# A change to a kernel

A Trainium2 kernel in Tile for eight cores. Each change is traced through the code before it is run; then its result is given, and at the end why.

## The inputs

From the reference program:

~~~python
kernel_name = 'mk_prb_d2_jaxref_r8_00fd4c'
~~~

The reference program's inputs, by name, type and shape, before any split over the cores:

~~~text
L0_attn_query: bfloat16 [2, 512, 256]
L0_attn_w_q: bfloat16 [256, 2048]
L0_attn_b_q: bfloat16 [2048]
L0_attn_w_k: bfloat16 [256, 2048]
L0_attn_b_k: bfloat16 [2048]
L0_attn_w_v: bfloat16 [256, 2048]
L0_attn_b_v: bfloat16 [2048]
L0_attn_w_o: bfloat16 [2048, 256]
L0_attn_b_o: bfloat16 [256]
L0_ffn_sim_matrix: bfloat16 [256, 32]
L0_ffn_gates: bfloat16 [32]
L0_ffn_w_q: bfloat16 [32, 64, 256]
L0_ffn_w_k: bfloat16 [32, 64, 256]
L0_ffn_w_v: bfloat16 [32, 64, 256]
L0_ffn_o_weights: bfloat16 [32, 64, 256]
L1_attn_Wq: bfloat16 [256, 256]
L1_attn_bq: bfloat16 [256]
L1_attn_Wk: bfloat16 [256, 256]
L1_attn_bk: bfloat16 [256]
L1_attn_Wv: bfloat16 [256, 256]
L1_attn_bv: bfloat16 [256]
L1_attn_Wo: bfloat16 [256, 256]
L1_attn_bo: bfloat16 [256]
L1_ffn_gate_weight: bfloat16 [8, 256]
L1_ffn_gate_up_proj: bfloat16 [8, 1024, 256]
L1_ffn_down_proj: bfloat16 [8, 256, 512]
~~~

## The kernel

This version passes the check below. Parts that the changes do not touch are left out, as marked.

~~~python
import math
from contextlib import ExitStack
import ml_dtypes
import numpy as np
import concourse.bass as bass
import concourse.tile as tile
from concourse import mybir
from concourse.libnrt import (
    PhysicalAddress,
    get_dma_mask_from_physical,
    logical_to_physical_core_id,
)
BF = mybir.dt.bfloat16
F32 = mybir.dt.float32
U32 = mybir.dt.uint32
POOL = mybir.EngineType.Pool
ALU = mybir.AluOpType
ACTF = mybir.ActivationFunctionType
AX = mybir.AxisListType
NEG = -1e30
C8 = ("core_a", "core_b", "hbm")
C4 = ("core_b", "hbm")
# ... lines 23 to 35 left out
def _peers(arm):
    base = arm.logical - arm.logical % 8
    res = []
    for r in range(8):
        ph = logical_to_physical_core_id(base + r, arm.node_id_4)
        res.append((PhysicalAddress.from_phys(ph), get_dma_mask_from_physical(arm.pa.phys, ph)))
    return res
def _pick(masks, per):
    taken = 0
    res = [0] * len(masks)
    for k in sorted(range(len(masks)), key=lambda i: bin(masks[i]).count("1")):
        free = [e for e in range(16) if (masks[k] >> e) & 1 and not (taken >> e) & 1][:per]
        assert len(free) == per, (masks, per)
        res[k] = sum(1 << e for e in free)
        taken |= res[k]
    return res
def _consts():
# ... lines 53 to 56 left out
    id32 = (p[:, None] % 32 == np.arange(32)[None, :]).astype(np.float32)
# ... lines 58 to 63 left out
    iota8 = np.tile(np.arange(8, dtype=np.float32)[None, :], (128, 1))
# ... lines 65 to 84 left out
    for r in range(4):
        for n in range(4):
            pos = 128 * n + 32 * r + np.arange(32) - 511
            a = -256.0 * ((-pos) // 256)
            krow[0:3, n // 2, r, :, n % 2, :] = a
            krow[3:6, n // 2, r, :, n % 2, :] = pos - a
    qk = np.stack([qrow.reshape(6, 2048), krow.reshape(6, 2048)], axis=1).astype(ml_dtypes.bfloat16)
    return cb, cf, maske, qk
def kernel(tc, ins, outs):
    nc = tc.nc
    PE, ACT, DVE, GP, SP = nc.tensor, nc.scalar, nc.vector, nc.gpsimd, nc.sync
    ET = mybir.EngineType
    I = ins
# ... lines 98 to 105 left out
    with (
        tc.sbuf_pool(name="sb", bufs=1) as sb,
        tc.sbuf_pool(name="wk", bufs=3) as wk,
        tc.psum_pool(name="psA", bufs=4) as psA,
        tc.psum_pool(name="psB", bufs=2) as psB,
        tc.psum_pool(name="psC", bufs=2) as psC,
        tc.manual_schedule(engines={ET.PE, ET.Activation, ET.DVE, ET.Pool, ET.SP}),
    ):
        def T(shape, dt, name):
            return sb.tile(shape, dt, name=name)
        def two(shape, dt, name):
            return [T(shape, dt, name + "ab"[k]) for k in range(2)]
        recv1 = two([128, 2, 256], BF, "recv1")
        XT = two([128, 8, 2, 64], BF, "XT")
        recvK = two([70, 4, 4, 64], BF, "recvK")
        recvV = two([128, 2, 256], BF, "recvV")
        recv3 = two([128, 4, 256], BF, "recv3")
        recv4 = two([64, 8, 256], BF, "recv4")
        xt = T([128, 4, 256], BF, "xt")
        xr = x[0].rearrange("(n p) c -> p n c", p=128)
# ... lines 126 to 131 left out
        wsb = {}
        for nm in ("q", "k", "v"):
            wsb[nm] = T([128, 2, 512], BF, "w" + nm)
        SP.dma_start(out=wsb["q"][:], in_=I["L0_attn_w_q"].rearrange("(a p) f -> p a f", p=128))
        ACT.dma_start(out=wsb["k"][:], in_=I["L0_attn_w_k"].rearrange("(a p) f -> p a f", p=128))
# ... lines 137 to 143 left out
        gatb = T([128, 32], BF, "gatb")
        SP.dma_start(out=gatb[:], in_=I["L0_ffn_gates"].rearrange("(o e) -> o e", o=1).to_broadcast([128, 32]))
        wo = T([128, 4, 256], BF, "wo")
        SP.dma_start(out=wo[:], in_=I["L0_attn_w_o"].rearrange("(h p) f -> p h f", p=128))
# ... lines 148 to 167 left out
        for t, nm in ((w1k, "Wk"), (w1v, "Wv"), (w1q, "Wq")):
# ... lines 169 to 171 left out
        for k, nm in enumerate(("bq", "bk", "bv")):
# ... lines 173 to 176 left out
        qkv = qk_d[:, 0, :].rearrange("p (g n c) -> p g n c", g=4, n=4)
# ... lines 178 to 186 left out
        id32 = cb[:, 320:352]
        hmk = cb[:, 352:416]
# ... lines 189 to 210 left out
        def ln0_stats(hf):
            for t in (2 * hf, 2 * hf + 1):
                st = wk.tile([128, 6], F32, name="bnst")
                DVE.bn_stats(out=st[:], in_=xt[:, t, :])
                DVE.bn_aggr(out=mv0[:, t, :], in_=st[:])
            ve = T([128, 2], F32, "ve0%d" % hf)
            DVE.tensor_scalar(out=ve[:], in0=mv0[:, 2 * hf:2 * hf + 2, 1], scalar1=1e-5, scalar2=None, op0=ALU.add)
            GP.tensor_tensor(out=rs0[:, 2 * hf:2 * hf + 2], in0=ve[:], in1=mh[:], op=ALU.pow)
        def ln0_norm(hf):
            for t in (2 * hf, 2 * hf + 1):
                DVE.tensor_scalar(out=xnb[:, t, :], in0=xt[:, t, :], scalar1=mv0[:, t, 0:1], scalar2=rs0[:, t:t + 1], op0=ALU.subtract, op1=ALU.mult)
        def ln0_T(hf):
            pt = psB.tile([128, 2, 256], BF, name="tpb", tag="b")
            for a in range(2):
                for t in range(2):
                    PE.transpose(pt[:, a, t * 128:(t + 1) * 128], xnb[:, 2 * hf + t, a * 128:(a + 1) * 128], ident)
            DVE.tensor_copy(out=xnT[:, :, 256 * hf:256 * hf + 256], in_=pt[:])
        bT = T([128, 12], F32, "bT")
        bqs = T([128, 4], F32, "bqs")
        def bias0():
            pb = psC.tile([128, 12], BF, name="pbias", tag="c")
            PE.transpose(pb[:], brow[:], ident[0:12, 0:12])
            DVE.tensor_copy(out=bT[:], in_=pb[:])
            DVE.tensor_scalar(out=bqs[:], in0=bT[:, 0:4], scalar1=SC0, scalar2=None, op0=ALU.mult)
        qT = T([128, 4, 512], BF, "qT")
        kT = T([128, 4, 512], BF, "kT")
        vv = T([128, 4, 512], BF, "vv")
        def qk_proj(h, hf):
            c0 = 256 * hf
            pq = psA.tile([128, 512], F32, name="pq", tag="a")
            for k, nm in enumerate("qk"):
                for a in range(2):
                    PE.matmul(pq[:, 256 * k:256 * k + 256], lhsT=wsb[nm][:, a, h * 128:(h + 1) * 128], rhs=xnT[:, a, c0:c0 + 256], start=a == 0, stop=a == 1)
            ACT.activation(out=qT[:, h, c0:c0 + 256], in_=pq[:, 0:256], func=ACTF.Identity, bias=bqs[:, h:h + 1], scale=SC0)
            ACT.activation(out=kT[:, h, c0:c0 + 256], in_=pq[:, 256:512], func=ACTF.Identity, bias=bT[:, 4 + h:5 + h])
        def v_proj(t):
            pv = psA.tile([128, 512], F32, name="pv", tag="a")
            for a in range(2):
                PE.matmul(pv[:], lhsT=xnT[:, a, t * 128:(t + 1) * 128], rhs=wsb["v"][:, a, :], start=a == 0, stop=a == 1)
            DVE.tensor_copy(out=vv[:, t, :], in_=pv[:])
        OT = two([128, 4, 256], BF, "OT")
        class Unit:
            def mx(self):
                self.nm = wk.tile([128, 1], F32, name="nm", bufs=6)
                DVE.tensor_reduce(out=self.nm[:], in_=self.S[:, 0:self.N], axis=AX.X, op=ALU.max, negate=True)
            def e(self):
                N = self.N
                self.P = wk.tile([128, 512], BF, name="P", bufs=5)
                rsum = wk.tile([128, 1], F32, name="rsum", bufs=6)
                ACT.activation(out=self.P[:, 0:N], in_=self.S[:, 0:N], func=ACTF.Exp, bias=self.nm[:], accum_out=rsum[:])
                self.rr = wk.tile([128, 1], F32, name="rr", bufs=8)
                DVE.reciprocal(out=self.rr[:], in_=rsum[:])
                if self.dc is not None:
                    self.D = wk.tile([128, 32], BF, name="D", bufs=5)
                    DVE.tensor_scalar(out=self.D[:], in0=self.dc, scalar1=self.rr[:], scalar2=None, op0=ALU.mult)
            def evac(self, pp, eng):
                N = self.N
                self.PT = wk.tile([128, 512], BF, name="PT", bufs=4)
                if eng:
                    ACT.copy(out=self.PT[:, 0:N], in_=pp[:, 0:N])
                else:
                    DVE.tensor_copy(out=self.PT[:, 0:N], in_=pp[:, 0:N])
        pos = {}
        class U0(Unit):
            def __init__(self, h, n):
                self.h, self.n, self.N, self.dc = h, n, 128 * (n + 1), None
            def s(self):
                h, n, N = self.h, self.n, self.N
                self.S = psA.tile([128, 512], F32, name="S", tag="a")
                PE.matmul(self.S[:, 0:N], lhsT=qT[:, h, n * 128:(n + 1) * 128], rhs=kT[:, h, 0:N], start=True, stop=True)
                PE.matmul(self.S[:, N - 128:N], lhsT=ident, rhs=maskd, start=False, stop=True, skip_group_check=True)
                self.mx()
            def t(self):
                pp = psB.tile([128, 512], BF, name="pp", tag="b")
                for kb in range(self.n + 1):
                    PE.transpose(pp[:, kb * 128:(kb + 1) * 128], self.P[:, kb * 128:(kb + 1) * 128], ident)
                self.evac(pp, 0)
            def p(self):
                h, n = self.h, self.n
                n2 = n % 2
                if n2 == 0:
                    pos[0] = psC.tile([128, 2, 128], F32, name="po", tag="c")
                    pos[1] = []
                po = pos[0]
                pos[1].append(self.rr)
                for kb in range(n + 1):
                    PE.matmul(po[:, n2, :], lhsT=self.PT[:, kb * 128:(kb + 1) * 128], rhs=vv[:, kb, h * 128:(h + 1) * 128], start=kb == 0, stop=kb == n)
                if n2:
                    self.O = wk.tile([128, 2, 128], BF, name="On", bufs=3)
                    for k in range(2):
                        ACT.activation(out=self.O[:, k, :], in_=po[:, k, :], func=ACTF.Copy, scale=pos[1][k][:])
            def q(self):
                h, n = self.h, self.n
                if n % 2:
                    pt = psB.tile([128, 2, 128], BF, name="pot", tag="b")
                    for k in range(2):
                        PE.transpose(pt[:, k, :], self.O[:, k, :], ident)
                    dst = OT[n // 2][:, h, :].rearrange("p (j n i) -> p n j i", n=2, j=4)
                    src = pt[:].rearrange("p n (j i) -> p n j i", j=4)
                    DVE.tensor_scalar(out=dst, in0=src, scalar1=bT[:, 8 + h:9 + h], scalar2=None, op0=ALU.add)
        wvd = T([128, 2, 64], BF, "wvd")
        wodT = T([128, 2, 64], BF, "wodT")
        wod = T([64, 256], BF, "wod")
        cT = T([64, 128], BF, "cT")
        def gating():
# ... lines 316 to 318 left out
            mr = T([128, 4], F32, "mr")
            DVE.tensor_tensor(out=mr[:], in0=rs0[:], in1=mv0[:, :, 0], op=ALU.mult)
            mrp = T([128, 4, 2], BF, "mrp")
            DVE.tensor_copy(out=mrp[:, :, 0], in_=mr[:])
            DVE.tensor_tensor(out=mrp[:, :, 1], in0=mr[:], in1=mrp[:, :, 0], op=ALU.subtract)
            ps = psC.tile([128, 3, 2], F32, name="psr", tag="c")
# ... lines 325 to 327 left out
            for t in range(4):
                PE.matmul(ps[:, 2, :], lhsT=onesb[:], rhs=mrp[:, t, :], start=t == 0, stop=t == 3)
            yield
            sm = T([128, 2, 33], F32, "sm")
            simf = T([128, 2, 32], F32, "simf")
            GP.tensor_copy(out=simf[:], in_=simb[:])
            DVE.tensor_tensor(out=sm[:, :, 0:32], in0=simb[:], in1=simb[:], op=ALU.mult)
            s3 = T([128, 3], F32, "s3")
            DVE.tensor_reduce(out=s3[:], in_=ps[:], axis=AX.X, op=ALU.add)
            sr = T([128, 2], F32, "sr")
            DVE.tensor_scalar(out=sr[:], in0=s3[:, 0:2], scalar1=s3[:, 2:3], scalar2=None, op0=ALU.subtract)
            DVE.tensor_tensor(out=sm[:, :, 32], in0=sr[:], in1=sr[:], op=ALU.mult)
            srb = T([128, 2, 128], F32, "srb")
            for a in range(2):
                DVE.tensor_scalar(out=srb[:, a, :], in0=onesf[:], scalar1=sr[:, a:a + 1], scalar2=None, op0=ALU.mult)
            pn = psC.tile([128, 72], F32, name="pn", tag="c")
# ... lines 344 to 359 left out
            pr = psC.tile([128, 33], F32, name="prn", tag="c")
# ... lines 361 to 406 left out
            R = T([128, 4], BF, "R")
            DVE.tensor_scalar(out=R[:], in0=rm, scalar1=ec[:], scalar2=None, op0=ALU.mult)
            yield
            for src, dst in ((fv, wvd), (fo, wodT)):
                pw = psC.tile([128, 2, 16, 4], F32, name="pw", tag="c")
# ... lines 412 to 416 left out
            pz = psC.tile([64, 256], BF, name="pz", tag="c")
# ... lines 418 to 426 left out
            pc = psC.tile([64, 128], F32, name="pc", tag="c")
            for a in range(2):
                PE.matmul(pc[:], lhsT=wvd[:, a, :], rhs=xoT[:, a, :, :].rearrange("p n i -> p (n i)"), start=a == 0, stop=a == 1)
            DVE.tensor_copy(out=cT[:], in_=pc[:])
            yield
        guT = T([128, 2, 1024], BF, "guT")
        dpT = T([128, 4, 256], BF, "dpT")
        gwT = T([128, 2, 8], BF, "gwT")
        bT1 = T([64, 12], F32, "bT1")
        def ffn_prep():
            pgw = psC.tile([128, 32], BF, name="pgw", tag="c")
# ... lines 438 to 440 left out
            DVE.tensor_copy(out=gwT[:].rearrange("p a e -> p (a e)"), in_=pgw[:, 0:16])
            DVE.tensor_copy(out=bT1[:], in_=pgw[0:64, 16:28])
            yield
            for a in range(2):
                for hh in range(2):
                    pt = psC.tile([128, 512], BF, name="ptw", tag="c")
                    for t in range(4):
                        PE.transpose(pt[:, t * 128:(t + 1) * 128], gu[:, 4 * hh + t, a * 128:(a + 1) * 128], ident)
                    DVE.tensor_copy(out=guT[:, a, 512 * hh:512 * hh + 512], in_=pt[:])
                    yield
            for t2 in range(2):
                pt = psC.tile([128, 2, 256], BF, name="ptw", tag="c")
                for t in range(2):
                    for a in range(2):
                        PE.transpose(pt[:, t, a * 128:(a + 1) * 128], dpw[:, a, (2 * t2 + t) * 128:(2 * t2 + t + 1) * 128], ident)
                ACT.activation(out=dpT[:, 2 * t2:2 * t2 + 2, :], in_=pt[:], func=ACTF.Copy, scale=0.5)
                yield
        part = two([128, 2, 256], BF, "part")
        xT1 = two([128, 2, 64], BF, "xT1")
        K1 = two([64, 4, 64], BF, "K1")
        V1 = two([64, 256], BF, "V1")
        ysend = two([128, 4, 256], BF, "ysend")
        fin = two([64, 256], BF, "fin")
        x1 = two([64, 256], F32, "x1")
        OTc = two([64, 4, 64], BF, "OTc")
        Dw = two([128, 4, 64], BF, "Dw")
        cc = s1 = s2 = skv = s3 = s4 = None
        stack = ExitStack()
        def open_collective():
            nonlocal cc, s1, s2, skv, s3, s4
            GP.memset(recv4[0][:], 0)
            GP.memset(recv4[1][:], 0)
            cc = stack.enter_context(tc.collective(
                replica_groups=[list(range(8))],
                shared_outs=[t[:] for t in (*recv1, *XT, *recvK, *recvV, *recv3, *recv4)],
                sems=10,
            ))
            s1, s2, skv, s3, s4 = (cc.sems[2 * k:2 * k + 2] for k in range(5))
        def arms():
            for arm in tc.SwitchCoreId([POOL], n=256):
                yield arm.logical % 8, _peers(arm)
        def xfer(peer, mask, sem, pieces):
            d = lambda ap: bass.Dst(ap, rid=peer.rid, pnc=peer.pnc, write_sem=sem.sem)
            if len(pieces) == 1:
                return bass.RemoteDMATransfer(dma_engine_mask=mask, srcs=[pieces[0][0]], dsts=[d(pieces[0][1])], alu_op=0)
            return bass.RemoteDMATransfer(dma_engine_mask=mask, pieces=[([s], [d(t)]) for s, t in pieces], alu_op=0)
        def out_proj(hf):
            pp = psA.tile([128, 2, 256], F32, name="ppart", tag="a")
            for jp in range(2):
                for h in range(4):
                    PE.matmul(pp[:, jp, :], lhsT=OT[hf][:, h, jp * 128:(jp + 1) * 128], rhs=wo[:, h, :], start=h == 0, stop=h == 3)
            ACT.copy(out=part[hf][:], in_=pp[:])
            for me, pr in arms():
                b, m = me - me % 4, me % 4
                ms = _pick([pr[b + k][1] for k in range(4)], 4)
                cc.remote_dma_fused([
                    xfer(pr[b + k][0], ms[k], s1[hf],
                         [(part[hf][64 * (k % 2):64 * (k % 2) + 64, k // 2, :], recv1[hf][64 * (m % 2):64 * (m % 2) + 64, m // 2, :])])
                    for k in range(4)])
            cc.wait_inc(s1[hf], 16, acquire=[recv1[hf][:]])
        def token_chain(hf):
            px = psC.tile([64, 256], F32, name="px", tag="c")
            PE.matmul(px[:], lhsT=onesb[0:1, 0:64], rhs=bo[:, 0, :], start=True, stop=False)
            PE.matmul(px[:], lhsT=cT[:, 64 * hf:64 * hf + 64], rhs=wod[:], start=False, stop=False)
            for r in range(2):
                PE.matmul(px[:], lhsT=id2, rhs=recv1[hf][:, r, :], start=False, stop=r == 1)
            DVE.tensor_tensor(out=x1[hf][:], in0=px[:], in1=xo[hf][:], op=ALU.add)
            st = wk.tile([64, 6], F32, name="bnst1")
            DVE.bn_stats(out=st[:], in_=x1[hf][:])
            mv = T([64, 2], F32, "mv1%d" % hf)
            DVE.bn_aggr(out=mv[:], in_=st[:])
            ve = T([64, 1], F32, "ve1%d" % hf)
            DVE.tensor_scalar(out=ve[:], in0=mv[:, 1:2], scalar1=1e-5, scalar2=None, op0=ALU.add)
            rs = T([64, 1], F32, "rs1%d" % hf)
            GP.tensor_tensor(out=rs[:], in0=ve[:], in1=mh[0:64, 0:1], op=ALU.pow)
            yield
            xh = wk.tile([64, 256], BF, name="xh", bufs=2)
            DVE.tensor_scalar(out=xh[:], in0=x1[hf][:], scalar1=mv[:, 0:1], scalar2=rs[:], op0=ALU.subtract, op1=ALU.mult)
            pt = psC.tile([128, 2, 64], BF, name="pt1", tag="c")
            for a in range(2):
                PE.transpose(pt[:, a, :], xh[:, a * 128:(a + 1) * 128], ident[0:64, 0:64])
            DVE.tensor_copy(out=xT1[hf][:], in_=pt[:])
            xTd = wk.tile([128, 2, 2, 64], BF, name="xTd", bufs=2)
            ACT.copy(out=xTd[:], in_=pt[:].unsqueeze(2).to_broadcast([128, 2, 2, 64]))
            for me, pr in arms():
                ms = _pick([pr[k][1] for k in range(8)], 2)
                cc.remote_dma_fused([xfer(pr[k][0], ms[k], s2[hf], [(xT1[hf][:], XT[hf][:, me, :, :])]) for k in range(8)])
            cc.wait_inc(s2[hf], 16, acquire=[XT[hf][:]])
            pk = psC.tile([128, 4, 64], F32, name="pk1", tag="c")
# ... lines 530 to 532 left out
            pv = psC.tile([64, 256], F32, name="pv1", tag="c")
            for a in range(2):
                PE.matmul(pv[:], lhsT=xT1[hf][:, a, :], rhs=w1v[:, a, :], start=a == 0, stop=a == 1)
            ACT.copy(out=V1[hf][:], in_=pv[:])
            DVE.tensor_tensor(
                out=K1[hf][:], in0=pk[0:64, :, :], in1=bT1[:, 4:8].unsqueeze(2).to_broadcast([64, 4, 64]), op=ALU.add)
            for me, pr in arms():
                b, m = me - me % 4, me % 4
                ms = _pick([pr[b + k][1] for k in range(4)], 4)
                cc.remote_dma_fused([
                    xfer(pr[b + k][0], ms[k], skv[hf],
                         [(K1[hf][:, :, :], recvK[hf][0:64, m, :, :])]
                         + [(V1[hf][32 * n:32 * n + 32, :], recvV[hf][32 * m:32 * m + 32, n, :]) for n in range(2)])
                    for k in range(4)])
            cc.wait_inc(skv[hf], 16, acquire=[recvK[hf][:], recvV[hf][:]])
            yield
            pq = psC.tile([128, 4, 64], F32, name="pq1", tag="c")
            for g in range(4):
                for a in range(2):
                    PE.matmul(pq[:, g, :], lhsT=w1q[:, a, g * 64:g * 64 + 128], rhs=xT1[hf][:, a, :], start=a == 0, stop=a == 1)
            Q1 = wk.tile([64, 4, 64], BF, name="Q1", bufs=2)
            DVE.tensor_tensor(out=Q1[:], in0=pq[0:64, :, :], in1=bT1[:, 0:4].unsqueeze(2).to_broadcast([64, 4, 64]), op=ALU.add)
            for g in range(4):
                (DVE if g < 2 else GP).tensor_tensor(
                    out=Qz[hf][0:64, g, :].rearrange("p (n h i) -> p n h i", n=2, h=4),
                    in0=Q1[:, g, :].rearrange("p (n i) -> p n i", n=2).unsqueeze(2).to_broadcast([64, 2, 4, 32]),
                    in1=blk4.unsqueeze(1).unsqueeze(3).to_broadcast([64, 2, 4, 32]), op=ALU.mult)
            xf = wk.tile([64, 256], F32, name="xf", bufs=2)
            GP.tensor_scalar(out=xf[:], in0=x1[hf][:], scalar1=mv[:, 0:1], scalar2=rs[:], op0=ALU.subtract, op1=ALU.mult)
            xl = wk.tile([64, 256], BF, name="xl", bufs=2)
            GP.tensor_tensor(out=xl[:], in0=xf[:], in1=xh[:], op=ALU.subtract)
            yield
            yield
            pt2 = psC.tile([128, 2, 64], BF, name="pt2", tag="c")
            for a in range(2):
                PE.transpose(pt2[:, a, :], xl[:, a * 128:(a + 1) * 128], ident[0:64, 0:64])
            xTl = wk.tile([128, 2, 2, 64], BF, name="xTl", bufs=2)
            DVE.tensor_copy(out=xTl[:], in_=pt2[:].unsqueeze(2).to_broadcast([128, 2, 2, 64]))
            yield
            pr_ = psC.tile([128, 8], F32, name="prt", tag="c")
            for k, src in enumerate((xTd, xTl)):
                for a in range(2):
                    PE.matmul(pr_[:], lhsT=src[:, a, :, :].rearrange("p d t -> p (d t)"), rhs=gwT[:, a, :], start=k == 0 and a == 0, stop=k == 1 and a == 1)
# ... lines 576 to 583 left out
            DVE.tensor_copy(out=ixf[:], in_=ix[:, 0:2])
            dl = T([128, 1], F32, nm("dl"))
            DVE.tensor_tensor(out=dl[:], in0=mx[:, 1:2], in1=mx[:, 0:1], op=ALU.subtract)
            e2 = T([128, 1], F32, nm("e2"))
            ACT.activation(out=e2[:], in_=dl[:], func=ACTF.Exp)
            yield
            ww = T([128, 2], F32, nm("ww"))
            d2 = T([128, 1], F32, nm("d2"))
            DVE.tensor_scalar(out=d2[:], in0=e2[:], scalar1=1.0, scalar2=None, op0=ALU.add)
            DVE.reciprocal(out=ww[:, 0:1], in_=d2[:])
            DVE.tensor_tensor(out=ww[:, 1:2], in0=e2[:], in1=ww[:, 0:1], op=ALU.mult)
            o1 = T([128, 4, 2], F32, nm("o1"))
            o1f = o1[:].rearrange("p a b -> p (a b)")
            o2 = T([128, 8], F32, nm("o2"))
            DVE.tensor_scalar(out=o1f, in0=iota8, scalar1=ixf[:, 0:1], scalar2=ww[:, 0:1], op0=ALU.is_equal, op1=ALU.mult)
            DVE.tensor_scalar(out=o2[:], in0=iota8, scalar1=ixf[:, 1:2], scalar2=ww[:, 1:2], op0=ALU.is_equal, op1=ALU.mult)
            DVE.tensor_tensor(out=o1f, in0=o1f, in1=o2[:], op=ALU.add)
            os0 = T([128, 4], F32, nm("os0"))
            DVE.tensor_scalar(out=os0[:], in0=o1[:, :, 0], scalar1=par[:, 0:1], scalar2=None, op0=ALU.mult)
            os1 = T([128, 4], F32, nm("os1"))
            DVE.scalar_tensor_tensor(out=os1[:], in0=o1[:, :, 1], scalar=par[:, 1:2], in1=os0[:], op0=ALU.mult, op1=ALU.add)
            for ep in range(4):
                GP.tensor_scalar(out=Dw[hf][:, ep, :], in0=id2, scalar1=os1[:, ep:ep + 1], scalar2=None, op0=ALU.mult)
            yield
        def ffn1(hf):
            hT = wk.tile([128, 4, 512], BF, name="hT", bufs=2)
            for it in range(4):
                pgt = psA.tile([128, 512], F32, name="pgt", tag="a")
                for a in range(2):
                    PE.matmul(pgt[:], lhsT=guT[:, a, it * 128:(it + 1) * 128], rhs=XT[hf][:, :, a, :], start=a == 0, stop=a == 1)
                put = psA.tile([128, 512], F32, name="put", tag="a")
                for a in range(2):
                    PE.matmul(put[:], lhsT=guT[:, a, 512 + it * 128:512 + (it + 1) * 128], rhs=XT[hf][:, :, a, :], start=a == 0, stop=a == 1)
                th = wk.tile([128, 512], BF, name="th", bufs=3)
                ACT.activation(out=th[:], in_=pgt[:], func=ACTF.Tanh, scale=0.5)
                sg = wk.tile([128, 512], BF, name="sg", bufs=3)
                DVE.scalar_tensor_tensor(out=sg[:], in0=th[:], scalar=1.0, in1=pgt[:], op0=ALU.add, op1=ALU.mult)
                DVE.tensor_tensor(out=hT[:, it, :], in0=put[:], in1=sg[:], op=ALU.mult)
                yield
            for rp in range(2):
                py = psA.tile([128, 2, 256], F32, name="py", tag="a")
                for r in range(2):
                    for it in range(4):
                        PE.matmul(py[:, r, :], lhsT=hT[:, it, (2 * rp + r) * 128:(2 * rp + r + 1) * 128], rhs=dpT[:, it, :], start=it == 0, stop=it == 3)
                ACT.copy(out=ysend[hf][:, 2 * rp:2 * rp + 2, :], in_=py[:])
                if rp == 0:
                    yield
            for me, pr in arms():
                ms = _pick([pr[k][1] for k in range(8)], 2)
# ... lines 633 to 636 left out
            cc.wait_inc(s3[hf], 16, acquire=[recv3[hf][:]])
            yield
        class U1(Unit):
            def q(self):
                pass
            def __init__(self, g, n):
                self.g, self.n, self.N, self.dc = g, n, 128 * (n + 1), id32
            def s(self):
                g, n, N = self.g, self.n, self.N
                hf, n2 = n // 2, n % 2
                self.S = psA.tile([128, 512], F32, name="S1", tag="a")
                for k in range(hf + 1):
                    c1 = 256 if k < hf else N
                    PE.matmul(
                        self.S[:, 256 * k:c1].rearrange("p (n r i) -> p n r i", r=4, i=32),
                        lhsT=Qz[hf][:, g, n2 * 128:(n2 + 1) * 128],
                        rhs=recvK[k][:, :, g, 0:(c1 - 256 * k) // 4].rearrange("p r (n i) -> p n r i", i=32),
                        start=True, stop=True)
                PE.matmul(self.S[:, N - 128:N], lhsT=ident, rhs=mask1[:], start=False, stop=True, skip_group_check=True)
                self.mx()
            def t(self):
                pp = psB.tile([128, 512], BF, name="pp1", tag="b")
                for kb in range(self.n + 1):
                    PE.transpose(pp[:, kb * 128:(kb + 1) * 128], self.P[:, kb * 128:(kb + 1) * 128], ident)
                self.evac(pp, self.n % 2)
            def p(self):
                g, n = self.g, self.n
                hf, n2 = n // 2, n % 2
                if n2 == 0:
                    pos[4] = psC.tile([128, 2, 64], F32, name="po1", tag="c")
                    pos[2] = wk.tile([128, 2, 64], BF, name="Om", bufs=3)
                    pos[3] = []
                pos[3].append(self.D)
                for kb in range(n + 1):
                    PE.matmul(pos[4][:, n2, :], lhsT=self.PT[:, kb * 128:(kb + 1) * 128], rhs=recvV[kb // 2][:, kb % 2, g * 64:(g + 1) * 64], start=kb == 0, stop=kb == n)
                if n2:
                    DVE.tensor_tensor(out=pos[2][:], in0=pos[4][:], in1=hmk.unsqueeze(1).to_broadcast([128, 2, 64]), op=ALU.mult)
                    pcm = psC.tile([64, 64], F32, name="pcm", tag="c")
                    for k in range(2):
                        PE.matmul(pcm[:, 32 * k:32 * k + 32], lhsT=pos[2][:, k, :], rhs=pos[3][k][:], start=True, stop=True)
                    ACT.activation(out=OTc[hf][:, g, :], in_=pcm[:], func=ACTF.Identity, bias=bT1[:, 8 + g:9 + g])
        def final(hf):
            pf = psC.tile([64, 256], F32, name="pf", tag="c")
            PE.matmul(pf[:], lhsT=onesb[0:1, 0:64], rhs=bo[:, 1, :], start=True, stop=False)
            for e in range(4):
                PE.matmul(pf[:], lhsT=Dw[hf][:, e, :], rhs=recv3[hf][:, e, :], start=False, stop=False)
            for g in range(4):
                PE.matmul(pf[:], lhsT=OTc[hf][:, g, :], rhs=wo1[:, g, :], start=False, stop=g == 3)
            DVE.tensor_tensor(out=fin[hf][:], in0=pf[:], in1=x1[hf][:], op=ALU.add)
            for me, pr in arms():
                cc.remote_dma_fused([xfer(pr[0][0], pr[0][1], s4[hf], [(fin[hf][:, :], recv4[hf][:, me, :])])])
                if me == 0:
                    cc.wait_inc(s4[hf], 96, acquire=[recv4[hf][:]])
            for n in range(2):
                for a in range(2):
                    SP.dma_start(
                        out=out[a].rearrange("(n j i) c -> n i j c", n=4, j=4)[2 * hf + n],
                        in_=recv4[hf][32 * n:32 * n + 32, 4 * a:4 * a + 4, :])
        ln0_stats(0)
        ln0_stats(1)
        ln0_norm(0)
        ln0_T(0)
        bias0()
        qk_proj(0, 0)
        v_proj(0)
        v_proj(1)
        ln0_norm(1)
        qk_proj(1, 0)
        ln0_T(1)
        units = [U0(h, n) for h in range(4) for n in (0, 1)] + [U0(h, n) for h in range(4) for n in (2, 3)]
        units += [None] * 4
        units += [U1(g, n) for g in range(4) for n in (0, 1)] + [U1(g, n) for g in range(4) for n in (2, 3)]
        tasks = []
        def call(f, *a):
            def g():
                f(*a)
                yield
            return g()
        def qkv_rest():
            qk_proj(2, 0)
            yield
            v_proj(2)
            yield
            qk_proj(3, 0)
            yield
            qk_proj(0, 1)
            yield
            v_proj(3)
            yield
            for h in (1, 2, 3):
                qk_proj(h, 1)
                yield
        at = {
                0: [("qkv", ()), ("gating", ())],
                6: [("open", ())],
                8: [("prep", ())],
                11: [("op", (0,))],
                14: [("tok", (0,))],
                17: [("ffn", (0,))],
                19: [("op", (1,))],
                22: [("tok", (1,))],
                25: [("ffn", (1,))],
                30: [("fin", (0,))],
                40: [("fin", (1,))],
            }
        L = len(units)
        total = L + 4
        def stage(k, nm):
            if 0 <= k < L and units[k] is not None:
                getattr(units[k], nm)()
        r = 0
        while r < total or tasks or r <= max(at):
            stage(r, "s")
            stage(r - 2, "t")
            stage(r - 1, "e")
            stage(r - 3, "p")
            stage(r - 4, "q")
            for f, a in at.get(r, ()):
                fn = dict(qkv=qkv_rest, gating=gating, prep=ffn_prep, op=out_proj, tok=token_chain, ffn=ffn1, fin=final, open=open_collective)[f]
                if f in ("op", "fin", "open"):
                    tasks.append(call(fn, *a))
                else:
                    tasks.append(fn(*a))
            for t in list(tasks):
                try:
# ... lines 762 to 767 left out
~~~

## The check

Each version is built for the chip and then run in the instruction-level simulator with its race detector on. The run must end, and the outputs must be finite and agree with the reference within bounds. A version can fail by a data race, a semaphore race, a deadlock, NaN or inf, wrong values, a read of memory that it has not written, or a refusal by the build. The simulator fills memory that was never written with NaN and refuses most reads of bytes that still belong to an earlier tile. Tile gives a tile its slot at its first write; tiles of one tag take their slots in the order in which the code first writes them, while other ready work may be reordered; a deadlock over slots is found when the kernel is built.

## Change 1, to the kernel above

~~~diff
--- before.py
+++ after.py
@@ -106,9 +106,9 @@
     with (
         tc.sbuf_pool(name="sb", bufs=1) as sb,
         tc.sbuf_pool(name="wk", bufs=3) as wk,
-        tc.psum_pool(name="psA", bufs=4) as psA,
+        tc.psum_pool(name="psA", bufs=3) as psA,
         tc.psum_pool(name="psB", bufs=2) as psB,
-        tc.psum_pool(name="psC", bufs=2) as psC,
+        tc.psum_pool(name="psC", bufs=3) as psC,
         tc.manual_schedule(engines={ET.PE, ET.Activation, ET.DVE, ET.Pool, ET.SP}),
     ):
         def T(shape, dt, name):
@@ -118,7 +118,7 @@
         recv1 = two([128, 2, 256], BF, "recv1")
         XT = two([128, 8, 2, 64], BF, "XT")
         recvK = two([70, 4, 4, 64], BF, "recvK")
-        recvV = two([128, 2, 256], BF, "recvV")
+        recvV = two([128, 2, 4, 65], BF, "recvV")
         recv3 = two([128, 4, 256], BF, "recv3")
         recv4 = two([64, 8, 256], BF, "recv4")
         xt = T([128, 4, 256], BF, "xt")
@@ -234,7 +234,8 @@
             DVE.tensor_scalar(out=bqs[:], in0=bT[:, 0:4], scalar1=SC0, scalar2=None, op0=ALU.mult)
         qT = T([128, 4, 512], BF, "qT")
         kT = T([128, 4, 512], BF, "kT")
-        vv = T([128, 4, 512], BF, "vv")
+        vv = T([128, 4, 4, 129], BF, "vv")
+        GP.memset(vv[:, :, :, 128:129], 1.0)
         def qk_proj(h, hf):
             c0 = 256 * hf
             pq = psA.tile([128, 512], F32, name="pq", tag="a")
@@ -247,7 +248,11 @@
             pv = psA.tile([128, 512], F32, name="pv", tag="a")
             for a in range(2):
                 PE.matmul(pv[:], lhsT=xnT[:, a, t * 128:(t + 1) * 128], rhs=wsb["v"][:, a, :], start=a == 0, stop=a == 1)
-            DVE.tensor_copy(out=vv[:, t, :], in_=pv[:])
+            dst, src = vv[:, t, :, 0:128], pv[:].rearrange("p (h d) -> p h d", h=4)
+            if t % 2:
+                ACT.copy(out=dst, in_=src)
+            else:
+                DVE.tensor_copy(out=dst, in_=src)
         OT = two([128, 4, 256], BF, "OT")
         class Unit:
             def mx(self):
@@ -256,15 +261,9 @@
             def e(self):
                 N = self.N
                 self.P = wk.tile([128, 512], BF, name="P", bufs=5)
-                rsum = wk.tile([128, 1], F32, name="rsum", bufs=6)
-                ACT.activation(out=self.P[:, 0:N], in_=self.S[:, 0:N], func=ACTF.Exp, bias=self.nm[:], accum_out=rsum[:])
-                self.rr = wk.tile([128, 1], F32, name="rr", bufs=8)
-                DVE.reciprocal(out=self.rr[:], in_=rsum[:])
-                if self.dc is not None:
-                    self.D = wk.tile([128, 32], BF, name="D", bufs=5)
-                    DVE.tensor_scalar(out=self.D[:], in0=self.dc, scalar1=self.rr[:], scalar2=None, op0=ALU.mult)
-            def evac(self, pp, eng):
-                N = self.N
+                ACT.activation(out=self.P[:, 0:N], in_=self.S[:, 0:N], func=ACTF.Exp, bias=self.nm[:])
+            def t1(self):
+                N, pp, eng = self.N, self.pp, self.ev
                 self.PT = wk.tile([128, 512], BF, name="PT", bufs=4)
                 if eng:
                     ACT.copy(out=self.PT[:, 0:N], in_=pp[:, 0:N])
@@ -272,33 +271,33 @@
                     DVE.tensor_copy(out=self.PT[:, 0:N], in_=pp[:, 0:N])
         pos = {}
         class U0(Unit):
+            ev = 0
             def __init__(self, h, n):
-                self.h, self.n, self.N, self.dc = h, n, 128 * (n + 1), None
+                self.h, self.n, self.N = h, n, 128 * (n + 1)
             def s(self):
                 h, n, N = self.h, self.n, self.N
                 self.S = psA.tile([128, 512], F32, name="S", tag="a")
                 PE.matmul(self.S[:, 0:N], lhsT=qT[:, h, n * 128:(n + 1) * 128], rhs=kT[:, h, 0:N], start=True, stop=True)
                 PE.matmul(self.S[:, N - 128:N], lhsT=ident, rhs=maskd, start=False, stop=True, skip_group_check=True)
-                self.mx()
-            def t(self):
+            def t0(self):
                 pp = psB.tile([128, 512], BF, name="pp", tag="b")
                 for kb in range(self.n + 1):
                     PE.transpose(pp[:, kb * 128:(kb + 1) * 128], self.P[:, kb * 128:(kb + 1) * 128], ident)
-                self.evac(pp, 0)
+                self.pp = pp
             def p(self):
                 h, n = self.h, self.n
                 n2 = n % 2
                 if n2 == 0:
-                    pos[0] = psC.tile([128, 2, 128], F32, name="po", tag="c")
-                    pos[1] = []
+                    pos[0] = psC.tile([128, 2, 129], F32, name="po", tag="c")
                 po = pos[0]
-                pos[1].append(self.rr)
                 for kb in range(n + 1):
-                    PE.matmul(po[:, n2, :], lhsT=self.PT[:, kb * 128:(kb + 1) * 128], rhs=vv[:, kb, h * 128:(h + 1) * 128], start=kb == 0, stop=kb == n)
+                    PE.matmul(po[:, n2, :], lhsT=self.PT[:, kb * 128:(kb + 1) * 128], rhs=vv[:, kb, h, :], start=kb == 0, stop=kb == n)
                 if n2:
+                    rr = wk.tile([128, 2], F32, name="rr")
+                    DVE.reciprocal(out=rr[:], in_=po[:, :, 128])
                     self.O = wk.tile([128, 2, 128], BF, name="On", bufs=3)
                     for k in range(2):
-                        ACT.activation(out=self.O[:, k, :], in_=po[:, k, :], func=ACTF.Copy, scale=pos[1][k][:])
+                        ACT.activation(out=self.O[:, k, :], in_=po[:, k, 0:128], func=ACTF.Copy, scale=rr[:, k:k + 1])
             def q(self):
                 h, n = self.h, self.n
                 if n % 2:
@@ -307,7 +306,10 @@
                         PE.transpose(pt[:, k, :], self.O[:, k, :], ident)
                     dst = OT[n // 2][:, h, :].rearrange("p (j n i) -> p n j i", n=2, j=4)
                     src = pt[:].rearrange("p n (j i) -> p n j i", j=4)
-                    DVE.tensor_scalar(out=dst, in0=src, scalar1=bT[:, 8 + h:9 + h], scalar2=None, op0=ALU.add)
+                    if h % 2:
+                        ACT.activation(out=dst, in_=src, func=ACTF.Identity, bias=bT[:, 8 + h:9 + h])
+                    else:
+                        DVE.tensor_scalar(out=dst, in0=src, scalar1=bT[:, 8 + h:9 + h], scalar2=None, op0=ALU.add)
         wvd = T([128, 2, 64], BF, "wvd")
         wodT = T([128, 2, 64], BF, "wodT")
         wod = T([64, 256], BF, "wod")
@@ -458,7 +460,9 @@
         part = two([128, 2, 256], BF, "part")
         xT1 = two([128, 2, 64], BF, "xT1")
         K1 = two([64, 4, 64], BF, "K1")
-        V1 = two([64, 256], BF, "V1")
+        V1 = two([64, 4, 65], BF, "V1")
+        for k in range(2):
+            GP.memset(V1[k][:, :, 64:65], 1.0)
         ysend = two([128, 4, 256], BF, "ysend")
         fin = two([64, 256], BF, "fin")
         x1 = two([64, 256], F32, "x1")
@@ -485,7 +489,7 @@
                 return bass.RemoteDMATransfer(dma_engine_mask=mask, srcs=[pieces[0][0]], dsts=[d(pieces[0][1])], alu_op=0)
             return bass.RemoteDMATransfer(dma_engine_mask=mask, pieces=[([s], [d(t)]) for s, t in pieces], alu_op=0)
         def out_proj(hf):
-            pp = psA.tile([128, 2, 256], F32, name="ppart", tag="a")
+            pp = psC.tile([128, 2, 256], F32, name="ppart", tag="c")
             for jp in range(2):
                 for h in range(4):
                     PE.matmul(pp[:, jp, :], lhsT=OT[hf][:, h, jp * 128:(jp + 1) * 128], rhs=wo[:, h, :], start=h == 0, stop=h == 3)
@@ -533,7 +537,7 @@
             pv = psC.tile([64, 256], F32, name="pv1", tag="c")
             for a in range(2):
                 PE.matmul(pv[:], lhsT=xT1[hf][:, a, :], rhs=w1v[:, a, :], start=a == 0, stop=a == 1)
-            ACT.copy(out=V1[hf][:], in_=pv[:])
+            ACT.copy(out=V1[hf][:, :, 0:64], in_=pv[:].rearrange("p (g d) -> p g d", g=4))
             DVE.tensor_tensor(
                 out=K1[hf][:], in0=pk[0:64, :, :], in1=bT1[:, 4:8].unsqueeze(2).to_broadcast([64, 4, 64]), op=ALU.add)
             for me, pr in arms():
@@ -542,7 +546,7 @@
                 cc.remote_dma_fused([
                     xfer(pr[b + k][0], ms[k], skv[hf],
                          [(K1[hf][:, :, :], recvK[hf][0:64, m, :, :])]
-                         + [(V1[hf][32 * n:32 * n + 32, :], recvV[hf][32 * m:32 * m + 32, n, :]) for n in range(2)])
+                         + [(V1[hf][32 * n:32 * n + 32, :, :], recvV[hf][32 * m:32 * m + 32, n, :, :]) for n in range(2)])
                     for k in range(4)])
             cc.wait_inc(skv[hf], 16, acquire=[recvK[hf][:], recvV[hf][:]])
             yield
@@ -611,7 +615,7 @@
                 pgt = psA.tile([128, 512], F32, name="pgt", tag="a")
                 for a in range(2):
                     PE.matmul(pgt[:], lhsT=guT[:, a, it * 128:(it + 1) * 128], rhs=XT[hf][:, :, a, :], start=a == 0, stop=a == 1)
-                put = psA.tile([128, 512], F32, name="put", tag="a")
+                put = psC.tile([128, 512], F32, name="put", tag="c")
                 for a in range(2):
                     PE.matmul(put[:], lhsT=guT[:, a, 512 + it * 128:512 + (it + 1) * 128], rhs=XT[hf][:, :, a, :], start=a == 0, stop=a == 1)
                 th = wk.tile([128, 512], BF, name="th", bufs=3)
@@ -621,7 +625,7 @@
                 DVE.tensor_tensor(out=hT[:, it, :], in0=put[:], in1=sg[:], op=ALU.mult)
                 yield
             for rp in range(2):
-                py = psA.tile([128, 2, 256], F32, name="py", tag="a")
+                py = psC.tile([128, 2, 256], F32, name="py", tag="c")
                 for r in range(2):
                     for it in range(4):
                         PE.matmul(py[:, r, :], lhsT=hT[:, it, (2 * rp + r) * 128:(2 * rp + r + 1) * 128], rhs=dpT[:, it, :], start=it == 0, stop=it == 3)
@@ -637,10 +641,11 @@
             cc.wait_inc(s3[hf], 16, acquire=[recv3[hf][:]])
             yield
         class U1(Unit):
-            def q(self):
-                pass
+            @property
+            def ev(self):
+                return self.n % 2
             def __init__(self, g, n):
-                self.g, self.n, self.N, self.dc = g, n, 128 * (n + 1), id32
+                self.g, self.n, self.N = g, n, 128 * (n + 1)
             def s(self):
                 g, n, N = self.g, self.n, self.N
                 hf, n2 = n // 2, n % 2
@@ -653,28 +658,32 @@
                         rhs=recvK[k][:, :, g, 0:(c1 - 256 * k) // 4].rearrange("p r (n i) -> p n r i", i=32),
                         start=True, stop=True)
                 PE.matmul(self.S[:, N - 128:N], lhsT=ident, rhs=mask1[:], start=False, stop=True, skip_group_check=True)
-                self.mx()
-            def t(self):
+            def t0(self):
                 pp = psB.tile([128, 512], BF, name="pp1", tag="b")
                 for kb in range(self.n + 1):
                     PE.transpose(pp[:, kb * 128:(kb + 1) * 128], self.P[:, kb * 128:(kb + 1) * 128], ident)
-                self.evac(pp, self.n % 2)
+                self.pp = pp
             def p(self):
                 g, n = self.g, self.n
                 hf, n2 = n // 2, n % 2
                 if n2 == 0:
-                    pos[4] = psC.tile([128, 2, 64], F32, name="po1", tag="c")
-                    pos[2] = wk.tile([128, 2, 64], BF, name="Om", bufs=3)
-                    pos[3] = []
-                pos[3].append(self.D)
+                    pos[4] = psC.tile([128, 2, 65], F32, name="po1", tag="c")
+                po = pos[4]
                 for kb in range(n + 1):
-                    PE.matmul(pos[4][:, n2, :], lhsT=self.PT[:, kb * 128:(kb + 1) * 128], rhs=recvV[kb // 2][:, kb % 2, g * 64:(g + 1) * 64], start=kb == 0, stop=kb == n)
+                    PE.matmul(po[:, n2, :], lhsT=self.PT[:, kb * 128:(kb + 1) * 128], rhs=recvV[kb // 2][:, kb % 2, g, :], start=kb == 0, stop=kb == n)
                 if n2:
-                    DVE.tensor_tensor(out=pos[2][:], in0=pos[4][:], in1=hmk.unsqueeze(1).to_broadcast([128, 2, 64]), op=ALU.mult)
-                    pcm = psC.tile([64, 64], F32, name="pcm", tag="c")
+                    rr = wk.tile([128, 2], F32, name="rr1")
+                    DVE.reciprocal(out=rr[:], in_=po[:, :, 64])
+                    self.O = wk.tile([128, 2, 64], BF, name="Om")
                     for k in range(2):
-                        PE.matmul(pcm[:, 32 * k:32 * k + 32], lhsT=pos[2][:, k, :], rhs=pos[3][k][:], start=True, stop=True)
-                    ACT.activation(out=OTc[hf][:, g, :], in_=pcm[:], func=ACTF.Identity, bias=bT1[:, 8 + g:9 + g])
+                        DVE.scalar_tensor_tensor(out=self.O[:, k, :], in0=po[:, k, 0:64], scalar=rr[:, k:k + 1], in1=hmk, op0=ALU.mult, op1=ALU.mult)
+            def q(self):
+                g, n = self.g, self.n
+                if n % 2:
+                    pcm = psB.tile([64, 64], F32, name="pcm", tag="b")
+                    for k in range(2):
+                        PE.matmul(pcm[:, 32 * k:32 * k + 32], lhsT=self.O[:, k, :], rhs=id32, start=True, stop=True)
+                    ACT.activation(out=OTc[n // 2][:, g, :], in_=pcm[:], func=ACTF.Identity, bias=bT1[:, 8 + g:9 + g])
         def final(hf):
             pf = psC.tile([64, 256], F32, name="pf", tag="c")
             PE.matmul(pf[:], lhsT=onesb[0:1, 0:64], rhs=bo[:, 1, :], start=True, stop=False)
@@ -693,16 +702,12 @@
                         out=out[a].rearrange("(n j i) c -> n i j c", n=4, j=4)[2 * hf + n],
                         in_=recv4[hf][32 * n:32 * n + 32, 4 * a:4 * a + 4, :])
         ln0_stats(0)
-        ln0_stats(1)
         ln0_norm(0)
         ln0_T(0)
         bias0()
         qk_proj(0, 0)
-        v_proj(0)
-        v_proj(1)
-        ln0_norm(1)
+        ln0_stats(1)
         qk_proj(1, 0)
-        ln0_T(1)
         units = [U0(h, n) for h in range(4) for n in (0, 1)] + [U0(h, n) for h in range(4) for n in (2, 3)]
         units += [None] * 4
         units += [U1(g, n) for g in range(4) for n in (0, 1)] + [U1(g, n) for g in range(4) for n in (2, 3)]
@@ -713,11 +718,17 @@
                 yield
             return g()
         def qkv_rest():
+            v_proj(0)
+            ln0_norm(1)
+            yield
+            ln0_T(1)
             qk_proj(2, 0)
             yield
+            v_proj(1)
+            yield
+            qk_proj(3, 0)
+            yield
             v_proj(2)
-            yield
-            qk_proj(3, 0)
             yield
             qk_proj(0, 1)
             yield
@@ -727,30 +738,33 @@
                 qk_proj(h, 1)
                 yield
         at = {
-                0: [("qkv", ()), ("gating", ())],
-                6: [("open", ())],
-                8: [("prep", ())],
-                11: [("op", (0,))],
-                14: [("tok", (0,))],
-                17: [("ffn", (0,))],
-                19: [("op", (1,))],
-                22: [("tok", (1,))],
-                25: [("ffn", (1,))],
-                30: [("fin", (0,))],
-                40: [("fin", (1,))],
-            }
+            0: [("qkv", ())],
+            1: [("gating", ())],
+            6: [("open", ())],
+            8: [("prep", ())],
+            12: [("op", (0,))],
+            15: [("tok", (0,))],
+            18: [("ffn", (0,))],
+            21: [("op", (1,))],
+            24: [("tok", (1,))],
+            28: [("ffn", (1,))],
+            33: [("fin", (0,))],
+            40: [("fin", (1,))],
+        }
         L = len(units)
-        total = L + 4
+        total = L + 5
         def stage(k, nm):
             if 0 <= k < L and units[k] is not None:
                 getattr(units[k], nm)()
         r = 0
         while r < total or tasks or r <= max(at):
+            stage(r - 3, "t0")
             stage(r, "s")
-            stage(r - 2, "t")
+            stage(r - 1, "mx")
             stage(r - 1, "e")
-            stage(r - 3, "p")
-            stage(r - 4, "q")
+            stage(r - 3, "t1")
+            stage(r - 4, "p")
+            stage(r - 5, "q")
             for f, a in at.get(r, ()):
                 fn = dict(qkv=qkv_rest, gating=gating, prep=ffn_prep, op=out_proj, tok=token_chain, ffn=ffn1, fin=final, open=open_collective)[f]
                 if f in ("op", "fin", "open"):
~~~

### Trace

1. The diff in order.
- Pools: psA 4→3 banks, psB stays 2, psC 2→3.
- `recvV` becomes [128,2,4,65]; `vv` becomes [128,4,4,129] with a GP memset of column 128.
- `v_proj` evacuates per head, on ACT for odd t.
- `e` loses `accum_out`, `rr` and `D`; `evac` becomes `t1`.
- U0: `t0` keeps `pp`, `po` is [128,2,129], `rr` comes from its column 128, and `q` uses ACT for odd h.
- `V1` is [64,4,65] with column 64 memset, and the transfer pieces widen to match.
- `ppart`, `put` and `py` move to tag "c".
- U1: `po1` is 65 wide, `Om` is normalised, and `pcm` moves into `q` under tag "b".
- The prologue, `qkv_rest`, the `at` table, the stage offsets and `total` change.

2. PSUM space. 3+2+3 = 8 banks, which is what exists. `po` is 2·129·4 = 1032 bytes, `po1` 520, `ppart`, `put` and `py` 2048, `pcm` 256. Each fits one 2 KiB bank.

3. Are q and k written before S reads them? Before the loop: `qk_proj(0,0)` and `qk_proj(1,0)`. Taking one segment per trip, `qkv_rest` gives r=0 v0 and norm(1); r=1 `ln0_T(1)` and qk(2,0); r=2 v1; r=3 qk(3,0); r=4 v2; r=5 qk(0,1); r=6 v3; r=7, 8, 9 qk(1..3,1). S of unit 4 (h=2) is at r=4, unit 6 (h=3) at r=6, unit 8 (h=0, n=2) at r=8, units 10, 12 and 14 at those trips. Every write is earlier. `ln0_stats(1)` stands before the loop, so `mv0` and `rs0` exist for `ln0_norm(1)` and for gating at r=1.

4. `vv`. `p` of unit 0 is at r=4 and needs block 0 (r=0); unit 1 at r=5 needs block 1 (r=2); unit 8 at r=12 needs block 2 (r=4); unit 9 at r=13 needs block 3 (r=6). Column 128 belongs to `GP.memset(vv[:, :, :, 128:129], 1.0)`, traced before all of these. No written column of a 129-wide row is left out.

5. Pipeline of one unit k: S at k, `mx` and `e` at k+1, `t0` and `t1` at k+3, `p` at k+4, `q` at k+5. In a trip `mx` precedes `e`, so `nm` exists. P (5 slots) lives from k+1 to k+3, PT (4 slots) from k+3 to k+4. `pos[0]` opens at even k and is used at k+1; the U0 and U1 keys differ. `self.O` is written by the odd unit and read by its own `q` one trip later. With L=36 the last `q` is at r=40, and `total` = 41 reaches it.

6. Consumers in `at`. OT[0] is finished by `q` of unit 7 at r=12, and stages run before tasks, so `op` (0) at 12 sees it. Unit 15's `q` is at 20 and `op` (1) at 21. OTc[0] is done by unit 27 at r=32, with `fin` (0) at 33. OTc[1] is done by unit 35 at r=40, and `fin` (1) in the same trip follows it. This last margin is zero trips but ordered by the text.

7. Token chain and FFN. tok(0): 15 first segment, 16 sends and acquires, 17 writes Qz[0]; U1's first S is unit 20 at r=20. tok(1): 24, 25, 26; unit 28's S at r=28 needs Qz[1] and recvK[1], both ready. ffn(0) at 18 follows XT[0]'s acquire at 16; ffn(1) at 28 follows 25. Prep from 8 finishes `dpT` at 14. Gating starts one trip later and tok(0) one later, so cT keeps its old distance; part of gating is left out. Dw[0] ends near r=21 and Dw[1] near 30, before their `final`.

8. Is tag "a" short with three slots? Each printed task segment creates at most one "a" tile, since `put`, `py` and `ppart` left. At S(r) the live ones are S(r-1), one task tile and S(r): three. S(r-1) is released by `mx` and `e`, which need nothing from S(r), so even a tighter order has no cycle.

9. Is tag "c" short? The long holder is `po`, from `p` of the even unit to the odd one. At r=16 unit 12 opens `po`; tok(0) then writes `pt1`, `pk1`, `pv1`. `pt1` is released by its DVE and ACT copies, both independent of `pk1`, so `pv1` takes that slot beside `po` and `pk1`. At r=12 `po` and `ppart` meet only short-lived prep tiles. At r=18 to 21 `put` is released by the hT product of its own trip; `pt2` and `prt` are short too. The gating tile `ps` crosses a yield at r=1→2, before `po` opens at 4. No printed wait forms a ring.

10. Tag "b". `pp` is written at the top of a trip and emptied by `t1` before that trip's `pot` or `pcm`, which `q` itself evacuates. Two slots suffice.

11. Accumulation in `po`. The second half's `start` clears bits over the bank, as the Trainium skill's PSUM page says, but not data. Half 0's group has already stopped, so column 128 of both halves and the products survive. `pcm` has two single-matmul groups on disjoint columns, each overwriting.

12. Collisions on `po`: DVE reads column 128, then ACT scales with `rr`. The ACT reads depend on `rr`, so they cannot overlap the reciprocal. In U1 all reads of `po1` are on DVE; `scalar_tensor_tensor` has one PSUM tensor, `hmk` in SBUF and `rr` as a pointer scalar, within the VectorE rule of one PSUM tensor input.

13. Arithmetic. Formerly D = id32·rr applied 1/sum per row on the contraction side; now the row of O carries rr and `hmk`, and id32 selects. The product is the same. The sum is now of the bf16 P values through the ones column, in fp32 PSUM, which matches the numerators. Masked P entries are exp of a huge negative, hence 0.

14. Does the ones column reach the receivers? `V1[k][:, :, 64:65]` is memset before any send and ACT writes only 0:64. The pieces send 4·65 elements to `recvV[hf][32 * m:32 * m + 32, n, :, :]`; m=0..3 and n=0,1 fill all 128 rows and both planes. Shapes agree on both sides. `skv` still sees four senders with four-engine masks and waits 16; the acquire covers the whole `recvV` tile.

15. Pool order of sends: op(1) at 21, ffn(0) at 23, tok(1) at 25, ffn(1) at 33 ahead of fin(0). All cores trace the same order, with separate semaphores per half, so no wait precedes its own send.

16. Operand legality: bf16 starts at odd multiples of 2 bytes are element aligned; the PSUM start at 516 bytes is a multiple of 4. GP touches only SBUF. SBUF growth is tens of bytes per partition and several small tiles went away.

17. Forecast: no fault follows from the printed lines. The riskiest new access is the read of the sum column in `po1`, closed by the `V1` memset and the widened transfer. The remaining doubt is slot pressure around the left-out gating lines, where tag "c" has one more slot than before.

Verdict before the run: it passes the check (chance of passing: 85 in 100).

### Result

The version passed the check.

## Why change 1 passed

A near version read memory that it had not written, or went out of bounds:

~~~text
concourse.bass_interp.WorkerFailure: Worker process crashed during simulation: 1 (exit code 1), 2 (exit code 1), 3 (exit code 1), 4 (exit code 1), 5 (exit code 1), 6 (exit code 1), 7 (exit code 1), 8 (exit code 1)
Worker 1 raised RuntimeError: Attempt to read data for sbuf tensor OTca_236 (id: 81) accessed memory that's uninitialized
(The other workers' errors are in this exception's `raised`, and on stderr.)
~~~

From that version to this one:

~~~diff
--- before.py
+++ after.py
@@ -749,6 +749,6 @@
             24: [("tok", (1,))],
             28: [("ffn", (1,))],
-            31: [("fin", (0,))],
-            42: [("fin", (1,))],
+            33: [("fin", (0,))],
+            40: [("fin", (1,))],
         }
         L = len(units)
~~~

The easiest break is `final(0)` being traced before every head of `OTc[0]` is written. Its loop `lhsT=OTc[hf][:, g, :]` reads g=0 to 3.

The writer sits in `q`, run by `stage(r - 5, "q")`. Block g=3 of `OTc[0]` comes from unit 27 (`U1(3, 1)`), so it is written at r=32. In the version that passed, `33: [("fin", (0,))]` puts the read one trip later.

The near version has `31: [("fin", (0,))]`. At r=31 `q` serves unit 26, whose even n writes nothing, so the g=3 read is traced one trip before its write. The message names `OTca_236`, which is `OTc[0]`. It names no slice, but units 21, 23 and 25 wrote g=0 to 2 at r=26, 28 and 30, so g=3 is the only block not yet written.

The deciding rule is Tile's: it takes dependencies from the traced order, so a read does not wait for a write traced after it. The message confirms uninitialised memory.

The kernel before the change wrote `OTc` in `p` by `stage(r - 3, "p")`. That reaches unit 27 at r=30, before the `fin` task of that same trip.

The other edited entry is safe both ways. Unit 35's `q` runs at r=40, ahead of the tasks of r=40, so 40 suffices and 42 was merely later.

The trace in hindsight. The forecast was right. Step 6 decided it: "OTc[0] is done by unit 27 at r=32, with `fin` (0) at 33" is exactly the margin the near version lacks. Step 17 named the sum column of `po1` as the riskiest access, while the near version broke on `OTc[0]`, which step 6 had already closed. Steps 7, 9 and 13 rest partly on left-out lines (gating, token chain, the mask constants). For this build and simulation the pass settles the slot doubt on tag "c" and the values. Chip behaviour was not run.

To carry over. When a change moves the write of a tile to a later stage of a software pipeline, recompute the trip of its last writer and check that every task reading the tile is traced after it, counting whether stages precede tasks within a trip.
